# A change to a kernel

A Trainium2 kernel in Tile for eight cores. Each change is traced through the code before it is run; then its result is given, and at the end why.

## The inputs

From the reference program:

~~~python
kernel_name = 'mk_metaformer_d1_conv_nchw384_r4_bbacc4'
~~~

The reference program's inputs, by name, type and shape, before any split over the cores:

~~~text
x: bfloat16 [4, 96, 56, 56]
L0_conv_xl: bfloat16 [1]
L0_conv_qkv_w: bfloat16 [288, 96]
L0_conv_proj_w: bfloat16 [96, 96]
L0_conv_proj_b: bfloat16 [96]
L0_ffn_gate_w: bfloat16 [96, 4]
L0_ffn_gate_b: bfloat16 [4]
L0_ffn_w1: bfloat16 [4, 96, 384]
L0_ffn_b1: bfloat16 [4, 384]
L0_ffn_w2: bfloat16 [4, 384, 96]
L0_ffn_b2: bfloat16 [4, 96]
~~~

## The kernel

This version passes the check below.

~~~python
import numpy as np
import ml_dtypes
import concourse.bass as bass
import concourse.tile as tile
from concourse import mybir
from concourse.libnrt import PhysicalAddress, ArmIdentity
from concourse.replica_groups import get_dma_mask_from_physical
F32 = mybir.dt.float32
BF16 = mybir.dt.bfloat16
ALU = mybir.AluOpType
ACT = mybir.ActivationFunctionType
AX = mybir.AxisListType
C = 96
NT = 16
P = 128
NW = 49
WARM = (6, 1, 8, 2, 6, 0, 0, 4, 5, 0, 5, 3, 1, 2, 1, 0, (0, 2, 0), 0)
def input_shard_spec():
    return {"x": (("core_a", "core_b"), None, "hbm", None)}
def window0(i):
    return min(2 * (i % 4), 5)
def _consts():
    cols = {}
    parts = []
    off = 0
    def add(name, a):
        nonlocal off
        full = np.zeros((128, a.shape[1]), np.float32)
        full[: a.shape[0]] = a
        cols[name] = (off, off + a.shape[1], a.shape[0])
        off += a.shape[1]
        parts.append(full)
    add("c96", 96.0 * np.eye(96) - 1.0)
    add("ident", np.eye(128))
    add("ones", np.ones((128, 1)))
    cols["early"] = (0, off, 128)
    hd = np.arange(96) // 12
    add("hm", (hd[:, None] == np.arange(8)[None, :]).astype(np.float32))
    add("dg", (np.arange(52)[:, None] // 4 == np.arange(13)[None, :]).astype(np.float32))
    p = np.arange(P)
    mask, p7, vm = [], [], []
    for i in range(NT):
        w = 2 * (i % 4) + p // 64
        ok = (w < 7) & ((i < 12) | (p % 64 < 32))
        k = window0(i) + np.arange(12) % 4
        w = np.minimum(w, 6)[:, None]
        mask.append(np.where((k >= w) & (k <= w + 2), 0.0, -1e30))
        vm.append(ok[:, None].astype(np.float32))
        p7.append((ok[:, None] & (w == np.arange(7))) / 64.0)
    add("p7", np.concatenate(p7, 1))
    add("vm", np.concatenate(vm, 1))
    add("mask", np.concatenate(mask, 1))
    g = np.zeros((6, 9))
    g[1:6, 1:8] = 1
    add("ing", g.reshape(1, 54))
    return np.concatenate(parts, 1).astype(ml_dtypes.bfloat16), cols
def kernel(tc, ins, outs):
    nc = tc.nc
    out = outs[0]
    arr, cols = _consts()
    NCC = arr.shape[1]
    ctab = nc.inline_tensor(arr, name="consttab")
    x_d = ins["x"][0].rearrange("c h w -> c (h w)")
    by_logical = {ArmIdentity(q, n=128).logical: ArmIdentity(q, n=128).pa for q in range(128)}
    with tc.sbuf_pool(name="sb", bufs=1) as sb, tc.psum_pool(name="ps", bufs=1) as ps, (
        tc.manual_schedule(
            engines={
                mybir.EngineType.PE, mybir.EngineType.Activation, mybir.EngineType.DVE,
                mybir.EngineType.Pool,
            }
        )
    ):
        nc.scalar.preload_act_table_set("natural_log_exp_and_others")
        def bank(b, name, shape, dt=F32):
            return ps.tile(shape, dt, name=name, offset=2048 * b)
        def opened(recv):
            cm = tc.collective(
                replica_groups=[list(range(8))], shared_outs=[recv], sems=1,
                alternate_barrier_sems=True,
            )
            return cm, cm.__enter__()
        def swap(block, recv, pairs):
            cm, col = block
            (sem,) = col.sems
            for arm in tc.SwitchCoreId([mybir.EngineType.Pool], n=128):
                rank = arm.logical % 8
                peer = by_logical[arm.logical - rank + (rank ^ 1)]
                for to, of in pairs:
                    col.remote_dma(
                        to, of, remote_sem=sem, pid=peer.pnc, routing_id=peer.rid,
                        dma_engine_mask=get_dma_mask_from_physical(
                            arm.pa.phys, peer.phys
                        ),
                    )
                n = bin(get_dma_mask_from_physical(peer.phys, arm.pa.phys)).count("1")
                col.wait_inc(sem, n * len(pairs), acquire=[recv])
            cm.__exit__(None, None, None)
        sfr = sb.tile([C, 2, 7], F32, name="sfr")
        first_swap = opened(sfr[:])
        wz = sb.tile([128, 512], BF16, name="wz")
        nc.vector.memset(wz[:], 0.0)
        def warm(n, cols=512, b=7):
            w = bank(b, "warm", [128, 512])
            for _ in range(n):
                nc.tensor.matmul(
                    w[:, 0:cols], wz[:, 0:128], wz[:, 0:cols], start=True, stop=True
                )
        warm(6)
        XN = sb.tile([C, 1568], BF16, name="XN")
        cst = sb.tile([128, NCC], BF16, name="cst")
        ne = cols["early"][1]
        nc.sync.dma_start(out=XN[:, 0:784], in_=x_d[:, 0:784])
        nc.scalar.dma_start(out=XN[:, 784:], in_=x_d[:, 784:])
        nc.sync.dma_start(out=cst[:, :ne], in_=ctab[:, 0:ne])
        nc.scalar.dma_start(out=cst[:, ne:], in_=ctab[:, ne:])
        def cc(name, rows=None):
            a, b, r = cols[name]
            return cst[: (rows or r), a:b]
        qkvw = sb.tile([C, 3, C], BF16, name="qkvw")
        qv = ins["L0_conv_qkv_w"].rearrange("(h s d) c -> s h d c", s=3, d=12)
        pw = sb.tile([C, C], BF16, name="pw")
        gwt = sb.tile([C, 4], BF16, name="gwt")
        pbt = sb.tile([C, 1], BF16, name="pbt")
        gbt = sb.tile([128, 4], BF16, name="gbt")
        nc.sync.dma_start(out=gwt[:], in_=ins["L0_ffn_gate_w"][:, :])
        for s in range(3):
            nc.sync.dma_start(out=qkvw[:, s, :], in_=qv[s])
        nc.sync.dma_start(out=pw[:], in_=ins["L0_conv_proj_w"][:, :])
        nc.sync.dma_start(out=pbt[:], in_=ins["L0_conv_proj_b"].rearrange("(c o) -> c o", o=1))
        nc.sync.dma_start(
            out=gbt[:],
            in_=ins["L0_ffn_gate_b"].rearrange("(o e) -> o e", o=1).broadcast_to([128, 4]),
        )
        W1 = sb.tile([C + 1, 4, 384], BF16, name="W1")
        nc.sync.dma_start(out=W1[0:C], in_=ins["L0_ffn_w1"].rearrange("e d h -> d e h"))
        nc.sync.dma_start(
            out=W1[C : C + 1], in_=ins["L0_ffn_b1"].rearrange("(o e) h -> o e h", o=1)
        )
        W2 = sb.tile([128, 4, 3, C], BF16, name="W2")
        for e in range(4):
            nc.sync.dma_start(
                out=W2[:, e], in_=ins["L0_ffn_w2"][e].rearrange("(k p) d -> p k d", p=128)
            )
        B2 = sb.tile([65, C], BF16, name="B2")
        nc.gpsimd.memset(B2[:], 0.0)
        nc.sync.dma_start(
            out=B2[:52], in_=ins["L0_ffn_b2"][:, :].unsqueeze(0).broadcast_to([13, 4, C])
        )
        pid_sp = nc.sync.partition_id()
        pid_dve = nc.vector.partition_id()
        half = pid_dve % 2
        other = (pid_dve + 1) % 2
        def const(name, v):
            t = sb.tile([128, 1], F32, name=name)
            nc.vector.memset(t[:], v)
            return t
        eps1 = const("eps1", 1e-6)
        eps2 = const("eps2", 1e-5)
        sfp = sb.tile([C, 6, 9], BF16, name="sfp")
        nc.vector.memset(sfp[:], 0.0)
        XO = sb.tile([C, 1664], BF16, name="XO")
        AT = sb.tile([65, 1664], BF16, name="AT")
        sq2 = sb.tile([C, 1664], BF16, name="sq2")
        TT = sb.tile([C + 1, 1568], BF16, name="TT")
        nc.vector.memset(AT[:], 0.0)
        nc.gpsimd.memset(XO[:, 1568:], 0.0)
        xcs = sb.tile([P, NT, 128], BF16, name="xcs")
        xn = sb.tile([P, NT, 128], BF16, name="xn")
        sq1 = sb.tile([C, 2048], BF16, name="sq1")
        XT = sb.tile([C, 2048], BF16, name="XT")
        for t in (XT, sq1):
            nc.gpsimd.memset(
                t[:, 0:1536].rearrange("c (q y) -> c q y", y=512)[:, :, 448:512], 0.0
            )
            nc.gpsimd.memset(t[:, 1536:], 0.0)
        nc.gpsimd.memset(xcs[:, :, 96:128], 0.0)
        nc.gpsimd.memset(xn[:, :, 96:128], 0.0)
        ones = sb.tile([P, 128], BF16, name="ones")
        nc.gpsimd.memset(ones[:], 1.0)
        Sown = sb.tile([C, 7, 2, 7], F32, name="Sown")
        nc.gpsimd.memset(Sown[:], 0.0)
        Srec = sb.tile([C, 7, 2, 7], F32, name="Srec")
        nc.gpsimd.memset(Srec[:, 0:2], 0.0)
        igt = sb.tile([C, 105], BF16, name="igt")
        nc.gpsimd.memset(igt[:, 104:105], 1.0)
        Ad = sb.tile([P, 4 * 234], BF16, name="Ad")
        nc.gpsimd.memset(Ad[:], 0.0)
        nc.gpsimd.tensor_copy(igt[:, 0:96], cc("ident")[:C, :C])
        Wvm = sb.tile([C, 8, C], BF16, name="Wvm")
        nc.gpsimd.tensor_tensor(
            Wvm[:],
            qkvw[:, 2, :].unsqueeze(1).broadcast_to([C, 8, C]),
            cc("hm").unsqueeze(2).broadcast_to([C, 8, C]),
            ALU.mult,
        )
        qm = sb.tile([C, 9, 36], BF16, name="qm")
        aT = sb.tile([NW, 8, 6, 9], BF16, name="aT")
        po = sb.tile([65, 105], BF16, name="po")
        poc = sb.tile([65, C], BF16, name="poc")
        MT = sb.tile([65, 128], BF16, name="MT")
        GR = ((0, 448), (448, 896), (896, 1344), (1344, 1568))
        offs = (half * 1120, half * 224 + 448, other * 672 + 224, other * 1344)
        def windows(t, q):
            if q < 3:
                return t[:, 512 * q : 512 * q + 448]
            return t[:, 1536:1984].rearrange("c (w y) -> c w y", y=64)[:, :, 0:32]
        def by_window(ap):
            return ap.rearrange("c (r w k) -> c w r k", w=7, k=8)
        for q in range(4):
            a, b = GR[q]
            dst = windows(XT, q)
            nc.vector.tensor_copy(
                dst.rearrange("c (w r k) -> c w r k", w=7, k=8) if q < 3
                else dst.rearrange("c w (r k) -> c w r k", k=8),
                by_window(XN[:, bass.ds(offs[q], b - a)]),
            )
        rs = sb.tile([P, NT], F32, name="rs")
        lnv = sb.tile([P, NT], F32, name="lnv")
        prs = sb.tile([P, NT, 7], BF16, name="prs")
        pss = bank(5, "pss", [128, NT])
        def tiles(q):
            return range(4 * q, 4 * q + 4)
        def ssum(q):
            for i in tiles(q):
                nc.tensor.matmul(
                    pss[:, i : i + 1], sq1[:, i * P : i * P + P], cc("ones")[:C, :],
                    start=True, stop=True,
                )
        def chan(q):
            a, b = GR[q]
            pxc = bank(q % 3, "pxc", [C, 512])[:, 0 : b - a]
            if q == 3:
                pxc = pxc.rearrange("c (w y) -> c w y", w=7)
            nc.tensor.matmul(pxc, cc("c96", C), windows(XT, q), start=True, stop=True)
            nc.scalar.activation(windows(sq1, q), pxc, ACT.Square, scale=1.0 / 96.0)
        def toks(q):
            n = len(tiles(q))
            pxt = bank((3, 4, 6, 3)[q], "pxt", [128, 512])[:, 0 : 96 * n].rearrange(
                "p (t c) -> p t c", c=96
            )
            for t, i in enumerate(tiles(q)):
                nc.tensor.matmul(
                    pxt[:, t, :], XT[:, i * P : i * P + P], cc("c96", C),
                    start=True, stop=True,
                )
            dst = xcs[:, 4 * q : 4 * q + n, 0:96]
            if q == 2:
                nc.scalar.activation(dst, pxt, ACT.Copy, scale=1.0 / 96.0)
            else:
                nc.vector.tensor_scalar(dst, pxt, 1.0 / 96.0, None, ALU.mult)
        chan(0)
        chan(1)
        toks(0)
        chan(2)
        ssum(0)
        toks(1)
        chan(3)
        ssum(1)
        toks(2)
        toks(3)
        ssum(2)
        ssum(3)
        pgc = bank(1, "pgc", [C, 4])
        nc.tensor.matmul(pgc[:], cc("c96", C), gwt[:], start=True, stop=True)
        psw = bank(2, "psw", [C, 2, C])
        for s in range(2):
            nc.tensor.matmul(
                psw[:, s, :], qkvw[:, s, :], cc("ident")[:C, :C], start=True, stop=True
            )
        nc.scalar.activation(lnv[:], pss[:P], ACT.Ln, bias=eps1[:P], scale=1.0 / 96.0)
        nc.scalar.activation(rs[:], lnv[:], ACT.Exp, scale=-0.5)
        nc.scalar.copy(igt[:, 96:100], pgc[:])
        warm(WARM[0], 256)
        nc.vector.tensor_tensor(
            prs[:],
            cc("p7").rearrange("p (t k) -> p t k", k=7),
            rs[:].unsqueeze(2).broadcast_to([P, NT, 7]),
            ALU.mult,
        )
        nc.gpsimd.tensor_tensor(
            xn[:, 8:16, 0:96], xcs[:, 8:16, 0:96],
            rs[:, 8:16].unsqueeze(2).broadcast_to([P, 8, 96]), ALU.mult,
        )
        def normalize(t0, t1):
            for i in range(t0, t1):
                nc.scalar.activation(
                    xn[:, i, 0:96], xcs[:, i, 0:96], ACT.Copy, scale=rs[:, i : i + 1]
                )
        normalize(0, 3)
        psf = [bank((6, 0)[j], "psf", [128, 14]) for j in range(2)]
        for j, qs in enumerate(((3, 2), (1, 0))):
            for q in qs:
                for i in tiles(q):
                    nc.tensor.matmul(
                        psf[j][:, 7 * (q % 2) : 7 * (q % 2) + 7], xcs[:, i, :], prs[:, i, :],
                        start=(i in (12, 4)), stop=True, skip_group_check=True,
                    )
        sfs = sb.tile([C, 2, 7], F32, name="sfs")
        nc.vector.tensor_copy(sfs[:], psf[0][:C].rearrange("c (a b) -> c a b", b=7))
        swap(first_swap, sfr[:], [(sfr[:], sfs[:])])
        nc.scalar.copy(sfp[:, 1:3, 1:8], psf[1][:C].rearrange("c (a b) -> c a b", b=7))
        nc.vector.tensor_copy(sfp[:, 3, 1:8], sfs[:, 0, :])
        second_swap = opened(Srec[:, 2:7])
        normalize(3, 8)
        for t in (qm, aT, po, poc, MT):
            nc.gpsimd.memset(t[:], 0.0)
        nc.gpsimd.memset(sq2[:, 1568:], 0.0)
        nc.gpsimd.memset(TT[C : C + 1, :], 1.0)
        nc.vector.tensor_tensor(igt[:, 100:104], pgc[:], igt[:, 96:100], ALU.subtract)
        rss = sb.tile([P, NT], F32, name="rss")
        nc.vector.tensor_scalar(rss[:], rs[:], float(C) ** -0.5, None, ALU.mult)
        WV = sb.tile([C, 8, 105], BF16, name="WV")
        warm(WARM[1], 256)
        NE = 105
        E = sb.tile([P, NT, 12], F32, name="E")
        sm = sb.tile([P, NT], F32, name="sm")
        rsum = sb.tile([P, NT], F32, name="rsum")
        mx = sb.tile([P, NT], F32, name="mx")
        d = sb.tile([P, NT, 12], F32, name="d")
        HG = ((0, 8), (8, 16))
        def masks(g):
            t0, t1 = HG[g]
            pl = bank(3 + g, "pl", [128, 512])[:, 0 : 12 * (t1 - t0)]
            nc.tensor.matmul(
                pl, cc("ident")[:P, :], cc("mask")[:, 12 * t0 : 12 * t1],
                start=True, stop=True, skip_group_check=True,
            )
            return pl
        def logits(g, pl):
            t0, t1 = HG[g]
            pl3 = pl.rearrange("p (t k) -> p t k", k=12)
            for i in range(t0, t1):
                q = i // 4
                nc.tensor.matmul(
                    pl3[:, i - t0, :],
                    XT[:, i * P : i * P + P],
                    sfp[:, q : q + 3, window0(i) : window0(i) + 4],
                    start=False, stop=True, skip_group_check=True,
                )
            return pl3[:P]
        pl1 = masks(1)
        pl0 = logits(0, masks(0))
        psp = bank(0, "psp", [C, NE])
        nc.tensor.matmul(psp[:], pw[:], igt[:], start=True, stop=True)
        psb = bank(1, "psb", [1, NE])
        nc.tensor.matmul(psb[:], pbt[:], igt[:], start=True, stop=True)
        g0, g1 = (slice(a, b) for a, b in HG)
        nc.vector.tensor_reduce(mx[:, g0], pl0, AX.X, ALU.max)
        nc.vector.tensor_tensor(sfp[:, 4, 1:8], sfs[:, 1, :], sfr[:, 1, :], ALU.add)
        nc.vector.tensor_copy(sfp[:, 5, 1:8], sfr[:, 0, :])
        warm(WARM[9], 256)
        pl1 = logits(1, pl1)
        def b12(a):
            return a.unsqueeze(2).broadcast_to([P, a.shape[1], 12])
        def shift(gs, pl3):
            nc.vector.tensor_tensor(d[:, gs, :], pl3, b12(mx[:, gs]), ALU.subtract)
        def scale(gs):
            nc.vector.tensor_tensor(d[:, gs, :], d[:, gs, :], b12(rss[:, gs]), ALU.mult)
            nc.scalar.activation(E[:, gs, :], d[:, gs, :], ACT.Exp)
        band = Ad[:].rearrange("p (q y) -> p q y", y=234)[:, :, 0:224].rearrange(
            "p q (t k) -> p q t k", k=56
        )[:, :, :, 0:27].rearrange("p q t (r c) -> p q t r c", c=9)[:, :, :, :, 0:4]
        def norm_rows(q0, q1):
            for q in range(q0, q1):
                g = slice(4 * q, 4 * q + 4)
                nc.vector.tensor_tensor(
                    band[:, q],
                    E[:, g, :].rearrange("p t (r c) -> p t r c", c=4),
                    rsum[:, g].unsqueeze(2).unsqueeze(3).broadcast_to([P, 4, 3, 4]),
                    ALU.mult,
                )
        pSA = bank(5, "pSA", [128, 2, 64])
        def sums(t0, t1):
            for v in range(2):
                for i in range(t0, t1):
                    q, t = i // 4, i % 4
                    st = window0(i)
                    one = (
                        ones[:] if q < 3 and t < 3
                        else cc("vm")[:, i : i + 1].broadcast_to([P, 128])
                    )
                    nc.tensor.matmul(
                        pSA[:, v, 9 * q : 9 * q + 27].rearrange("p (r c) -> p r c", c=9)[
                            :, :, st : st + 4
                        ],
                        xn[:, i, :] if v == 0 else one,
                        band[:, q, t],
                        start=(i == 0 and v == 0), stop=True, skip_group_check=True,
                    )
        shift(g0, pl0)
        scale(g0)
        nc.vector.tensor_reduce(mx[:, g1], pl1, AX.X, ALU.max)
        wT = sb.tile([C, 2, C], BF16, name="wT")
        nc.scalar.copy(wT[:], psw[:])
        pT = sb.tile([C, NE], BF16, name="pT")
        nc.scalar.copy(pT[:], psp[:])
        pbe = sb.tile([1, NE], BF16, name="pbe")
        nc.scalar.copy(pbe[:], psb[:])
        warm(WARM[2], 256)
        pwvs = []
        for g in range(2):
            pwv = bank((2, 0)[g], "pwv", [C, 4, NE])
            for h in range(4):
                nc.tensor.matmul(
                    pwv[:, h, :], Wvm[:, 4 * g + h, :], pT[:], start=True, stop=True
                )
            pwvs.append(pwv)
        warm(WARM[15], 256)
        shift(g1, pl1)
        nc.vector.tensor_reduce(sm[:, g0], E[:, g0, :], AX.X, ALU.add)
        scale(g1)
        nc.vector.reciprocal(rsum[:, g0], sm[:, g0])
        norm_rows(0, 2)
        sums(0, 8)
        nc.vector.tensor_reduce(sm[:, g1], E[:, g1, :], AX.X, ALU.add)
        nc.vector.reciprocal(rsum[:, g1], sm[:, g1])
        warm(WARM[14], 256)
        for q in (2, 3):
            norm_rows(q, q + 1)
            sums(4 * q, 4 * q + 4)
        for g in range(2):
            nc.scalar.copy(WV[:, 4 * g : 4 * g + 4, :], pwvs[g][:])
        inner = (
            pSA[:C, :, 0:54].rearrange("c v (a b) -> c a v b", b=9)[:, 1:6, :, 1:8]
        )
        Ssend = sb.tile([C, 5, 2, 7], F32, name="Ssend")
        nc.vector.tensor_copy(Ssend[:, ::-1], inner)
        for (a, b), off in zip(GR, offs):
            nc.vector.tensor_copy(XO[:, a:b], XN[:, bass.ds(off, b - a)])
        swap(second_swap, Srec[:, 2:7], [(Srec[:, 2:7], Ssend[:])])
        nc.scalar.copy(Sown[:, 0:5, 0, :], inner[:, :, 0, :])
        nc.scalar.activation(Sown[:, 0:5, 1, :], inner[:, :, 1, :], ACT.Copy, bias=1e-12)
        B2blk = sb.tile([65, 13, C], BF16, name="B2blk")
        nc.gpsimd.tensor_tensor(
            B2blk[:],
            B2[:].unsqueeze(1).broadcast_to([65, 13, C]),
            cc("dg", 65).unsqueeze(2).broadcast_to([65, 13, C]),
            ALU.mult,
        )
        for g in range(2):
            ptr = bank((6, 0)[g], "ptr", [54, 1024], BF16)
            for t in range(8):
                i = 8 * g + t
                lo = 225 * (i // 4) + 56 * (i % 4) - window0(i)
                nc.tensor.transpose(
                    ptr[:, t * P : t * P + P], Ad[:, lo : lo + 54], cc("ident")
                )
            for q in (2 * g, 2 * g + 1):
                rows = 4 if q == 3 else 8
                nc.scalar.copy(
                    by_window(AT[:54, GR[q][0] : GR[q][1]]),
                    ptr[:, 512 * (q % 2) : 512 * (q % 2) + 448].rearrange(
                        "k (w r c) -> k w r c", w=7, c=8
                    )[:, :, 0:rows, :],
                )
        warm(WARM[4], 256)
        St = sb.tile([C, 7, 2, 7], F32, name="St")
        nc.vector.tensor_tensor(St[:], Sown[:], Srec[:], ALU.add)
        ra = sb.tile([C, 7, 7], F32, name="ra")
        nc.vector.reciprocal(ra[:], St[:, :, 1, :])
        sft = sb.tile([C, 7, 7], BF16, name="sft")
        nc.vector.tensor_tensor(sft[:], St[:, :, 0, :], ra[:], ALU.mult)
        sfl = sft[:].rearrange("c a b -> c (a b)")
        pq = bank(1, "pq", [C, 35])
        pk = bank(2, "pk", [C, NW])
        nc.tensor.matmul(pq[:], wT[:, 0, :], sfl[:, 0:35], start=True, stop=True)
        nc.tensor.matmul(pk[:], wT[:, 1, :], sfl, start=True, stop=True)
        HGR = ((0, 3), (3, 6), (6, 8))
        for h0, h1 in HGR:
            nc.vector.scalar_tensor_tensor(
                qm[:, h0:h1, 0:35],
                pq[:].unsqueeze(1).broadcast_to([C, h1 - h0, 35]),
                12.0 ** -0.5,
                cc("hm")[:, h0:h1].unsqueeze(2).broadcast_to([C, h1 - h0, 35]),
                ALU.mult, ALU.mult,
            )
        kb = sb.tile([C, NW], BF16, name="kb")
        nc.scalar.copy(kb[:], pk[:])
        VP8 = sb.tile([NW, 8, NE], BF16, name="VP8")
        def values(g):
            pvp = bank((3, 4)[g], "pvp", [NW, 4, NE])
            nc.tensor.matmul(
                pvp[:].rearrange("n h o -> n (h o)"), sfl,
                WV[:, 4 * g : 4 * g + 4, :].rearrange("c h o -> c (h o)"),
                start=True, stop=True,
            )
            return pvp
        G = 108
        pvps = [values(0)]
        plg = []
        for i in range(3):
            plg.append(bank((5, 7, 1)[i], f"plg{i}", [G, NW]))
            nc.tensor.matmul(
                plg[i][:], qm[:, 3 * i : 3 * i + 3, :].rearrange("c a b -> c (a b)"), kb[:],
                start=True, stop=True, skip_group_check=True,
            )
        pvps.append(values(1))
        warm(WARM[17], 256, 6)
        NTK = 13
        LCH = ((0, 512), (512, 1024), (1024, 1536), (1536, 1568))
        CH = ((0, 512), (512, 1024), (1024, 1344), (1344, 1568))
        TL = [(128 * t, 128) for t in range(10)] + [(1280, 64), (1344, 128), (1472, 96)]
        CT = ((0, 4), (4, 8), (8, 11), (11, 13))
        L = [bank(k, f"L{k}", [C, 512]) for k in range(3)]
        sx = bank(6, "sx", [128, 512])
        pg = sx[:, 0:117].rearrange("p (t g) -> p t g", g=9)
        pxd = sx[:C, 128:160]
        pxs = [L[0][:], L[1][:], L[2][:], pxd]
        def rewarm(n):
            for _ in range(n):
                nc.tensor.matmul(
                    sx[:, 256:512], wz[:, 0:128], wz[:, 0:256], start=False, stop=True,
                    skip_group_check=True,
                )
        def spread_heads(i):
            n = (3, 3, 2)[i]
            src = pats[i][:].rearrange("n (h m) -> n h m", m=36)[:, 0:n, 0:35].rearrange(
                "n h (a b) -> n h a b", b=7
            )
            eng = nc.vector.tensor_copy if i < 2 else nc.scalar.copy
            eng(aT[:, 3 * i : 3 * i + n, 1:6, 1:8], src)
        amx = sb.tile([G, 3], F32, name="amx")
        ae = sb.tile([G, 3, NW], F32, name="ae")
        asm = sb.tile([G, 3], F32, name="asm")
        at = sb.tile([G, 3, NW], BF16, name="at")
        pats = []
        for i in range(3):
            nc.vector.tensor_reduce(amx[:, i : i + 1], plg[i][:], AX.X, ALU.max, negate=True)
            nc.scalar.activation(
                ae[:, i, :], plg[i][:], ACT.Exp, bias=amx[:, i : i + 1],
                accum_out=asm[:, i : i + 1],
            )
        for g in range(2):
            nc.scalar.copy(VP8[:, 4 * g : 4 * g + 4, :], pvps[g][:])
        for k in (0,):
            a, b = LCH[k]
            nc.tensor.matmul(pxs[k], cc("c96", C), XO[:, a:b], start=True, stop=False)
        for i in range(3):
            nc.vector.reciprocal(asm[:, i : i + 1], asm[:, i : i + 1])
            nc.vector.tensor_scalar(
                at[:, i, :], ae[:, i, :], asm[:, i : i + 1], None, ALU.mult
            )
            if i:
                spread_heads(i - 1)
            pats.append(bank((5, 7, 3)[i], "pat", [NW, G], BF16))
            nc.tensor.transpose(pats[i][:], at[:, i, :], cc("ident")[:G, :G])
            if i == 0:
                nc.tensor.matmul(
                    pxs[2], cc("c96", C), XO[:, 1024:1536], start=True, stop=False
                )
            if i == 1:
                for t, (a, n) in enumerate(TL):
                    nc.tensor.matmul(
                        pg[:, t, :], XO[:, a : a + 128], igt[:, 96:105],
                        start=(t == 0), stop=True, skip_group_check=True,
                    )
                nc.tensor.matmul(
                    pxd, cc("c96", C), XO[:, 1536:1568], start=False, stop=True,
                    skip_group_check=True,
                )
            rewarm(WARM[16][i])
        spread_heads(2)
        ppo = bank(4, "ppo", [54, NE])
        nc.tensor.matmul(ppo[:], cc("ing"), pbe[:], start=True, stop=False)
        for h in range(8):
            if h == 6:
                nc.tensor.matmul(
                    pxs[1], cc("c96", C), XO[:, 512:1024], start=True, stop=False
                )
                rewarm(WARM[6])
            nc.tensor.matmul(
                ppo[:], aT[:, h].rearrange("n a b -> n (a b)"), VP8[:, h, :],
                start=False, stop=(h == 7),
            )
        rewarm(WARM[7])
        nc.vector.tensor_scalar(
            poc[:54], ppo[:, 0:96], 96.0, ppo[:, 104:105], ALU.mult, ALU.subtract
        )
        nc.scalar.copy(po[:54], ppo[:])
        H = [sb.tile([128, 3, 512], BF16, name=f"h{j}") for j in range(3)]
        bigs = {}
        def hidden(i, k, e):
            a, b = CH[k]
            if k < 3:
                bigs[i] = big = bank(3 * (i % 2), "big", [128, 3, 512])
            else:
                bigs[i] = big = bank(2 * (i % 2), "bigs", [128, 4, 256])[:, 0:3]
            for j in range(3):
                nc.tensor.matmul(
                    big[:, j, 0 : b - a], W1[:, e, j * 128 : (j + 1) * 128], TT[:, a:b],
                    start=True, stop=True,
                )
        def first_half(i, k, e):
            n = CH[k][1] - CH[k][0]
            if i not in bigs:
                hidden(i, k, e)
            h = H[i % 3]
            j = 1 if i == 0 else 0
            nc.scalar.activation(h[:, j:, 0:n], bigs[i][:, j:, 0:n], ACT.Gelu)
            return h
        for k in (0, 1, 2):
            a, b = LCH[k]
            nc.tensor.matmul(pxs[k], poc[:], AT[:, a:b], start=False, stop=True)
        nc.tensor.matmul(
            pxd, poc[:], AT[:, 1536:1568], start=False, stop=True, skip_group_check=True
        )
        for t, (a, n) in enumerate(TL):
            nc.tensor.matmul(
                pg[:, t, :], AT[:, a : a + 128], po[:, 96:105],
                start=False, stop=True, skip_group_check=True,
            )
        x2c = sb.tile([C, 1568], BF16, name="x2c")
        def center(k):
            a, b = LCH[k]
            nc.vector.tensor_scalar(x2c[:, a:b], pxs[k], 1.0 / 96.0, None, ALU.mult)
        ln2 = sb.tile([128, NTK], F32, name="ln2")
        rsb = sb.tile([128, NTK], BF16, name="rsb")
        rsn = sb.tile([128, NTK], F32, name="rsn")
        px5 = bank(5, "px5", [128, 512])
        pssa = bank(7, "pssa", [128, 4])
        pssb = px5[:, 0:9]
        def square(k):
            a, b = LCH[k]
            nc.scalar.activation(sq2[:, a:b], pxs[k], ACT.Square, scale=1.0 / 96.0)
        def var(t0, t1, dst):
            for t in range(t0, t1):
                a = TL[t][0]
                nc.tensor.matmul(
                    dst[:, t - t0 : t - t0 + 1], sq2[:, a : a + 128], cc("ones")[:C, :],
                    start=True, stop=True,
                )
        def rln(t0, t1, src):
            nc.scalar.activation(
                ln2[:, t0:t1], src, ACT.Ln, bias=eps2[:], scale=1.0 / 96.0
            )
        def rexp(t0, t1):
            nc.scalar.activation(rsb[:, t0:t1], ln2[:, t0:t1], ACT.Exp, scale=-0.5)
        def spread(k):
            la, lb = LCH[k]
            for t, (a, n) in enumerate(TL):
                lo, hi = max(a, la), min(a + n, lb)
                if lo < hi:
                    nc.tensor.matmul(
                        prb[k][:, lo - la : hi - la],
                        rsb[:, t : t + 1].broadcast_to([128, C]),
                        cc("ident")[:, lo - a : hi - a], start=True, stop=True,
                    )
        def t4(name):
            return sb.tile([128, NTK, 4], F32, name=name)
        def b14(a):
            return a.unsqueeze(2).broadcast_to([128, NTK, 4])
        def norm(k):
            a, b = LCH[k]
            nc.vector.tensor_tensor(TT[0:C, a:b], prb[k][:, : b - a], x2c[:, a:b], ALU.mult)
        square(0)
        center(1)
        var(0, 4, pssa)
        square(2)
        nc.vector.tensor_tensor(sq2[:, 512:1024], x2c[:, 512:1024], x2c[:, 512:1024], ALU.mult)
        rln(0, 4, pssa[:])
        square(3)
        rexp(0, 4)
        center(0)
        nc.scalar.activation(x2c[:, 1024:1536], pxs[2], ACT.Copy, scale=1.0 / 96.0)
        warm(WARM[10], 256, 3)
        prb = {k: bank((3, 7)[k], f"prb{k}", [C, 512]) for k in range(2)}
        prb[3] = px5[:C, 64:96]
        var(4, 13, pssb)
        spread(0)
        rln(4, 13, pssb)
        rexp(4, 13)
        nc.scalar.activation(rsn[:], ln2[:], ACT.Exp, scale=-0.5)
        nc.scalar.preload_act_table_set("gelu_and_others")
        norm(0)
        center(3)
        g0 = t4("g0")
        nc.vector.tensor_copy(g0[:], pg[:, :, 0:4])
        mean = sb.tile([128, NTK], F32, name="mean")
        nc.vector.tensor_scalar(mean[:], pg[:, :, 8], 1.0 / 96.0, None, ALU.mult)
        g1 = t4("g1")
        nc.vector.tensor_tensor(g1[:], pg[:, :, 4:8], g0[:], ALU.add)
        warm(WARM[8], 256, 4)
        hidden(0, 0, 0)
        spread(1)
        spread(3)
        warm(WARM[12], 256, 6)
        hidden(1, 0, 1)
        warm(WARM[13], 256, 6)
        nc.vector.scalar_tensor_tensor(
            g1[:], g1[:], 1.0 / 96.0, b14(rsn[:]), ALU.mult, ALU.mult
        )
        nc.vector.tensor_tensor(
            g1[:], g1[:], gbt[:].unsqueeze(1).broadcast_to([128, NTK, 4]), ALU.add
        )
        gm = sb.tile([128, NTK], F32, name="gm")
        nc.vector.tensor_reduce(gm[:], g1[:], AX.X, ALU.max)
        nc.vector.tensor_tensor(g1[:], g1[:], b14(gm[:]), ALU.subtract)
        th = t4("th")
        nc.scalar.activation(H[0][:, 0:1, :], bigs[0][:, 0:1, :], ACT.Gelu)
        nc.scalar.activation(th[:], g1[:], ACT.Tanh, scale=0.5)
        g2 = t4("g2")
        gm2 = sb.tile([128, NTK], F32, name="gm2")
        nc.vector.tensor_scalar(g2[:], g1[:], 0.0, -1e30, ALU.is_ge, ALU.mult)
        nc.vector.tensor_tensor(g2[:], g2[:], g1[:], ALU.add)
        rd = t4("rd")
        nc.vector.tensor_scalar(rd[:], th[:], -1.0, 1.0, ALU.mult, ALU.add)
        nc.vector.tensor_reduce(gm2[:], g2[:], AX.X, ALU.max)
        nc.vector.reciprocal(rd[:], rd[:])
        g3 = t4("g3")
        nc.vector.tensor_tensor(g3[:], g1[:], b14(gm2[:]), ALU.is_ge)
        ge = t4("ge")
        nc.vector.scalar_tensor_tensor(ge[:], th[:], 1.0, rd[:], ALU.add, ALU.mult)
        gz = sb.tile([128, NTK], F32, name="gz")
        nc.vector.tensor_reduce(gz[:], ge[:], AX.X, ALU.add)
        nc.vector.tensor_tensor(g2[:], g3[:], ge[:], ALU.mult)
        gs2 = sb.tile([128, NTK], F32, name="gs2")
        nc.vector.tensor_reduce(gs2[:], g2[:], AX.X, ALU.add)
        nc.vector.scalar_tensor_tensor(gs2[:], gz[:], 1e-9, gs2[:], ALU.mult, ALU.add)
        nc.vector.reciprocal(gs2[:], gs2[:])
        M = t4("M")
        nc.vector.tensor_tensor(M[:], g2[:], b14(gs2[:]), ALU.mult)
        Mb = sb.tile([128, NTK, 4], BF16, name="Mb")
        norm(1)
        norm(3)
        nc.vector.tensor_copy(Mb[:], M[:])
        L0 = [sb.tile([C, 4, b - a], BF16, name=f"land{g}") for g, (a, b) in enumerate(CH[:3])]
        L1 = [sb.tile([C, 4, 448], BF16, name=f"back{g}") for g in range(3)]
        LM = sb.tile([C, 4, 448], BF16, name="middle")
        def staged(k):
            return L0[k][:, 0, :] if k < 3 else LM[:, 0, 0:224]
        pieces = (
            ((0, 448, 0, 0), (448, 512, 1, 0)),
            ((0, 384, 1, 64), (384, 512, 2, 0)),
            ((0, 320, 2, 128),),
            ((0, 128, 3, 224), (128, 224, 3, 352)),
        )
        small = [1]
        def sbank(name, shape, dt=F32):
            small[0] ^= 1
            return bank(6 + small[0], name, shape, dt)
        def gate_bias():
            pmt = bank(7, "pmt", [52, 128], BF16)
            nc.tensor.transpose(pmt[:], Mb[:].rearrange("p t e -> p (t e)"), cc("ident"))
            nc.vector.tensor_copy(MT[:52], pmt[:])
        acc = {}
        def products(k, e, h, b=None):
            py = sbank("py", [128, 4, C]) if b is None else bank(b, "py", [128, 4, C])
            t0, t1 = CT[k]
            for t in range(t0, t1):
                c0 = TL[t][0] - CH[k][0]
                for j in range(3):
                    nc.tensor.matmul(
                        py[:, t - t0, :], h[:, j, c0 : c0 + 128], W2[:, e, j, :],
                        start=(j == 0), stop=(j == 2),
                    )
            return py
        def accumulate(k, e, py, last):
            if e == 0:
                acc[k] = (
                    sb.tile([128, 4, C], F32, name="acc", tag="acc", bufs=2),
                    sb.tile([128, 4, C], BF16, name="accb", tag="accb", bufs=2),
                )
            ac, acb = acc[k]
            t0, t1 = CT[k]
            for t in range(t0, t1):
                m = TL[t][1]
                u = t - t0
                gcol = M[:m, t, e : e + 1]
                prev = mean[:m, t : t + 1].broadcast_to([m, C]) if e == 0 else ac[:m, u, :]
                nc.vector.scalar_tensor_tensor(
                    (acb if last else ac)[:m, u, :], py[:m, u, :], gcol, prev,
                    ALU.mult, ALU.add,
                )
        def second_half(k, e, h, b=None):
            accumulate(k, e, products(k, e, h, b), e == 3)
        def back(pf, k, part, us=None):
            a = CH[k][0]
            t0, t1 = CT[k]
            for t in range(t0, t1):
                if us is not None and t - t0 not in us:
                    continue
                m = TL[t][1]
                c0 = TL[t][0] - a
                nc.tensor.matmul(
                    pf[:, c0 : c0 + m], part[:m, t - t0, :], cc("ident")[:m, :m],
                    start=False, stop=True, skip_group_check=True,
                )
        def biases(k, b=None):
            a = CH[k][0]
            pf = sbank("pf", [C, 512]) if b is None else bank(b, "pf", [C, 512])
            t0, t1 = CT[k]
            for t in range(t0, t1):
                m = TL[t][1]
                c0 = TL[t][0] - a
                nc.tensor.matmul(
                    pf[:, c0 : c0 + m], B2blk[:, t, :], MT[:, :m],
                    start=(t == t0), stop=True, skip_group_check=True,
                )
            return pf
        def emit(pf, k):
            a, b = CH[k]
            nc.vector.tensor_tensor(staged(k), pf[:, : b - a], x2c[:, a:b], ALU.add)
        def finish(k, b=None):
            pf = biases(k, b)
            back(pf, k, acc[k][1])
            emit(pf, k)
        steps = [(k, e) for k in range(4) for e in range(4)]
        hs = {}
        for i in range(12):
            hs[i] = first_half(i, *steps[i])
            if i == 4:
                py = products(0, 2, hs[2])
                gate_bias()
                accumulate(0, 2, py, False)
            elif i >= 2:
                second_half(*steps[i - 2], hs[i - 2])
            if i >= 3 and steps[i - 3][1] == 3:
                finish(steps[i - 3][0])
            if i == 5:
                prb[2] = sbank("prb2", [C, 512])
                spread(2)
                norm(2)
        hs[12] = first_half(12, 3, 0)
        second_half(2, 2, hs[10])
        hs[13] = first_half(13, 3, 1)
        second_half(2, 3, hs[11])
        hs[14] = first_half(14, 3, 2)
        second_half(3, 0, hs[12])
        hs[15] = first_half(15, 3, 3)
        finish(2, 4)
        pfs = []
        for u, t in enumerate(range(*CT[3])):
            pfs.append(bank((5, 1)[u], "pf", [C, 512]))
            nc.tensor.matmul(
                pfs[u][:, : TL[t][1]], B2blk[:, t, :], MT[:, : TL[t][1]],
                start=True, stop=True, skip_group_check=True,
            )
        accumulate(3, 1, products(3, 1, hs[13]), True)
        yb = sb.tile([128, 2, 2, C], BF16, name="yb")
        t0 = CT[3][0]
        ms = [TL[t][1] for t in range(*CT[3])]
        py = products(3, 2, hs[14])
        pyl = []
        for u, t in enumerate(range(*CT[3])):
            pyl.append(bank((0, 2)[u], "pyl", [128, C]))
            c0 = TL[t][0] - CH[3][0]
            for j in range(3):
                nc.tensor.matmul(
                    pyl[u][:], hs[15][:, j, c0 : c0 + 128], W2[:, 3, j, :],
                    start=(j == 0), stop=(j == 2),
                )
        def scaled(u, e, src):
            m = ms[u]
            nc.scalar.activation(
                yb[:m, e - 2, u, :], src[:m], ACT.Copy, scale=M[:m, t0 + u, e : e + 1]
            )
        scaled(0, 2, py[:, 0, :])
        scaled(0, 3, pyl[0])
        scaled(1, 2, py[:, 1, :])
        m = ms[1]
        nc.vector.tensor_scalar(
            yb[:m, 1, 1, :], pyl[1][:m], M[:m, t0 + 1, 3:4], None, ALU.mult
        )
        for u in range(2):
            t = t0 + u
            lo, m = TL[t]
            for part in (acc[3][1], yb[:, 0], yb[:, 1]):
                nc.tensor.matmul(
                    pfs[u][:, :m], part[:m, u, :], cc("ident")[:m, :m],
                    start=False, stop=True, skip_group_check=True,
                )
            c0 = lo - CH[3][0]
            nc.vector.tensor_tensor(
                staged(3)[:, c0 : c0 + m], pfs[u][:, :m], x2c[:, lo : lo + m], ALU.add
            )
        places = [t[:, 1:4] for t in L0] + [t[:] for t in L1]
        places += [LM[:, 0, 224:448], LM[:, 1:4, :]]
        def place(d, img, lo, n):
            t = L1[d] if d < 3 else LM
            return t[:, img, lo : lo + n]
        arrived = []
        for k in range(4):
            got = [L0[k][:, 1:4]] if k < 3 else [LM[:, 0, 224:448], LM[:, 1:4, :]]
            if k < 3:
                got += [L1[d][:, :, lo : lo + n1 - n0] for n0, n1, d, lo in pieces[k]]
            arrived.append(got)
        with tc.collective(
            replica_groups=[list(range(8))], shared_outs=places, sems=4
        ) as col:
            sems = col.sems
            for arm in tc.SwitchCoreId([mybir.EngineType.Pool], n=128):
                rank = arm.logical % 8
                first = arm.logical - rank
                dst = by_logical[first]
                img = rank // 2
                if rank == 0:
                    col.wait_entry_barrier(synchronizes=places)
                for k in range(4):
                    if rank == 0:
                        tot = sum(
                            bin(get_dma_mask_from_physical(
                                by_logical[first + q].phys, dst.phys)).count("1")
                            * (len(pieces[k]) if q % 2 or k == 3 else 1)
                            for q in range(1, 8)
                        )
                        col.wait_inc(sems[k], tot, acquire=arrived[k])
                        continue
                    mask = get_dma_mask_from_physical(arm.pa.phys, dst.phys)
                    if rank % 2:
                        moves = [
                            (place(d, img, lo, n1 - n0), staged(k)[:, n0:n1])
                            for n0, n1, d, lo in pieces[k]
                        ]
                    elif k < 3:
                        moves = [(L0[k][:, img, :], staged(k))]
                    else:
                        moves = [
                            (LM[:, img, n0:n1], staged(k)[:, n0:n1])
                            for n0, n1, _, _ in pieces[k]
                        ]
                    for to, of in moves:
                        col.remote_dma(
                            to, of, remote_sem=sems[k], pid=dst.pnc, routing_id=dst.rid,
                            dma_engine_mask=mask,
                        )
            o = out.rearrange("i c h w -> c i (h w)")
            def store(d, src):
                nc.sync.dma_start(
                    out=o[:, :, d : d + src.shape[2]], in_=src, cond=(pid_sp == 0)
                )
            store(0, L0[0][:])
            store(2688, L1[0][:])
            store(512, L0[1][:])
            store(2240, L1[1][:])
            store(1792, L1[2][:, :, 0:128])
            store(1024, L0[2][:])
            store(1920, L1[2][:, :, 128:448])
            store(1344, LM[:])
~~~

## The check

Each version is built for the chip and then run in the instruction-level simulator with its race detector on. The run must end, and the outputs must be finite and agree with the reference within bounds. A version can fail by a data race, a semaphore race, a deadlock, NaN or inf, wrong values, a read of memory that it has not written, or a refusal by the build. The simulator fills memory that was never written with NaN and refuses most reads of bytes that still belong to an earlier tile. Tile gives a tile its slot at its first write; tiles of one tag take their slots in the order in which the code first writes them, while other ready work may be reordered; a deadlock over slots is found when the kernel is built.

## Change 1, to the kernel above

~~~diff
--- before.py
+++ after.py
@@ -14,7 +14,7 @@
 NT = 16
 P = 128
 NW = 49
-WARM = (6, 1, 8, 2, 6, 0, 0, 4, 5, 0, 5, 3, 1, 2, 1, 0, (0, 2, 0), 0)
+WARM = (6, 1, 8, 2, 6, 2, 0, 3, 5, 0, 5, 3, 1, 2, 1, 0, (0, 0, 0), 0)
 def input_shard_spec():
     return {"x": (("core_a", "core_b"), None, "hbm", None)}
 def window0(i):
@@ -532,6 +532,7 @@
             )
         for g in range(2):
             nc.scalar.copy(VP8[:, 4 * g : 4 * g + 4, :], pvps[g][:])
+        rewarm(WARM[5])
         for k in (0,):
             a, b = LCH[k]
             nc.tensor.matmul(pxs[k], cc("c96", C), XO[:, a:b], start=True, stop=False)
@@ -563,15 +564,11 @@
         ppo = bank(4, "ppo", [54, NE])
         nc.tensor.matmul(ppo[:], cc("ing"), pbe[:], start=True, stop=False)
         for h in range(8):
-            if h == 6:
-                nc.tensor.matmul(
-                    pxs[1], cc("c96", C), XO[:, 512:1024], start=True, stop=False
-                )
-                rewarm(WARM[6])
             nc.tensor.matmul(
                 ppo[:], aT[:, h].rearrange("n a b -> n (a b)"), VP8[:, h, :],
                 start=False, stop=(h == 7),
             )
+        nc.tensor.matmul(pxs[1], cc("c96", C), XO[:, 512:1024], start=True, stop=False)
         rewarm(WARM[7])
         nc.vector.tensor_scalar(
             poc[:54], ppo[:, 0:96], 96.0, ppo[:, 104:105], ALU.mult, ALU.subtract
@@ -680,9 +677,10 @@
         g1 = t4("g1")
         nc.vector.tensor_tensor(g1[:], pg[:, :, 4:8], g0[:], ALU.add)
         warm(WARM[8], 256, 4)
+        spread(3)
+        norm(3)
         hidden(0, 0, 0)
         spread(1)
-        spread(3)
         warm(WARM[12], 256, 6)
         hidden(1, 0, 1)
         warm(WARM[13], 256, 6)
@@ -721,7 +719,6 @@
         nc.vector.tensor_tensor(M[:], g2[:], b14(gs2[:]), ALU.mult)
         Mb = sb.tile([128, NTK, 4], BF16, name="Mb")
         norm(1)
-        norm(3)
         nc.vector.tensor_copy(Mb[:], M[:])
         L0 = [sb.tile([C, 4, b - a], BF16, name=f"land{g}") for g, (a, b) in enumerate(CH[:3])]
         L1 = [sb.tile([C, 4, 448], BF16, name=f"back{g}") for g in range(3)]
~~~

### Trace

1. The diff, in order.
 - `WARM`: index 5 goes 0→2, index 7 goes 4→3, index 16 goes (0,2,0)→(0,0,0).
 - New `rewarm(WARM[5])` after the `VP8` copies: two matmuls into `sx[:, 256:512]`, bank 6.
 - The `pxs[1]` matmul (bank 1) moves from before head 6 to after the head loop; `rewarm(WARM[6])`, count 0, goes.
 - `spread(3)` (bank 5, `px5[:C, 64:96]`) moves ahead of `hidden(0, 0, 0)`.
 - `norm(3)` (DVE, writes `TT[0:C, 1536:1568]`) moves up to follow `spread(3)`.

2. Counts. Index 16 is now three zeros, so `rewarm(WARM[16][i])` emits nothing. Index 7 gives three matmuls instead of four. Indices 5 and 6 have no other visible use. `rewarm` and `sx` are defined before the new call. Closed.

3. First write of `sx`. Before, the `i == 0` rewarm had count 0, and the `pg` matmul with `start=(t == 0)` wrote `sx` first. Now `start=False` matmuls do. Can they add onto old bytes in columns 256–511? The previous written tenant of bank 6 is `ptr` for g=0, `[54, 1024]` BF16. `warm(WARM[17], 256, 6)` has count 0 and writes nothing.

4. Written bits, by quadrant. `psf[0]` in bank 6 has its flag at i=12 and M=128, so it clears all four quadrants; its fourteen outputs set columns 0–13 only. Partitions 64–127 see no later write, so columns 256–511 are clear there.
 The eight `ptr` transposes cover partitions 0–53, hence quadrants 0 and 1. The Trainium skill's PSUM page says that a 2-byte transpose clears the bank's bits whatever its flag and was not seen to set them on its own outputs. By that, columns 256–511 are clear there too.
 The first rewarm overwrites with 0 (`wz` is memset to 0.0); the second adds 0 to 0. A model that set bits for transposes would leave words 448–511 of the last one (t=7, halves 896–1023) set, and an add would touch old `ptr` bytes. That remains a residual risk, not a finding.

5. Consequence for `pg` and `pxd`. The `pg` matmul at t=0 still has `start=True`, clearing the bank's bits. `pxd` at columns 128–159, with `start=False`, then overwrites. Reads of `sx` are `pg` (0–116) and `pxd` (128–159); no line reads 256–511. The later rewarm(3) finds clear bits. Values are unaffected.

6. Does the earlier `sx` write wait in a cycle? It needs the two `ptr` g=0 copies on ScalarE into `AT`. Those precede `kb`, the exponentials and the `VP8` copies on that engine, and take their input only from the transposes. No cycle; Tile orders this bank reuse.

7. `pxs[1]`. Bank 1 held `plg2`, last read by the `ae` activation, issued earlier. `ppo` is in bank 4, so `start=True` in bank 1 clears none of its bits. `XO[:, 512:1024]` was written long before. The closing matmul `pxs[k], poc[:], AT[:, a:b]`, with `start=False`, still comes later, and no read of `pxs[1]` falls between. Closed.

8. `spread(3)`. Only tile 12 (1472, 96) meets 1536–1568, so it writes 32 columns with `ident[:, 64:96]`. It reads `rsb[:, 12]`, written by `rexp(4, 13)` above. Its `start=True` clears bank 5 bits; `pssb` was already complete and is read by `rln(4, 13, pssb)` above, with no later accumulation. Closed.

9. `norm(3)` reads `prb[3]` from step 8 and `x2c[:, 1536:1568]` from `center(3)`, earlier on VectorE. One PSUM input and one SBUF input is legal. `TT` columns 1536–1567 have no earlier reader; chunk 3's `hidden` comes much later.

10. Bank 5 reuse. `hidden(1, 0, 1)` takes banks 3–5, so it must follow the last read of `px5`. That read is `norm(3)`, now ahead of it in the code as well. `norm(3)` waits on `spread(3)`, which waits on `rexp(4, 13)`; none waits on `hidden(0)`, the gate chain or `hidden(1)`. `hidden(0)` takes banks 0–2, whose `pxs` readers (`square`, `center`, the Copy into `x2c`) all precede it. `warm(WARM[12], 256, 6)` follows the `pg` and `center(3)` reads of `sx`. No deadlock and no unordered access is seen.

11. Weighing. No fault follows from the printed lines. The riskiest new access is the `start=False` rewarm that now writes `sx` first; it closes on the `ptr` transposes leaving clear bits and on `start=(t == 0)` of `pg` resetting the bank before anything read. If that reading of transposes fails, a read of `ptr`'s old bytes would be the failure. The forecast is a pass.

Verdict before the run: it passes the check (chance of passing: 71 in 100).

### Result

The version passed the check.

## Why change 1 passed

A near version read memory that it had not written, or went out of bounds:

~~~text
concourse.bass_interp.WorkerFailure: Worker process crashed during simulation: 1 (exit code 1), 2 (exit code 1), 3 (exit code 1), 4 (exit code 1), 5 (exit code 1), 6 (exit code 1), 7 (exit code 1), 8 (exit code 1)
Worker 1 raised RuntimeError: Attempt to read data for psum tensor px5_1092 (id: 44) accessed memory that's potentially conflicting with
- pSA_602 (line 75, id: 21)
(The other workers' errors are in this exception's `raised`, and on stderr.)
~~~

From that version to this one:

~~~diff
--- before.py
+++ after.py
@@ -677,7 +677,7 @@
         g1 = t4("g1")
         nc.vector.tensor_tensor(g1[:], pg[:, :, 4:8], g0[:], ALU.add)
-        norm(3)
         warm(WARM[8], 256, 4)
         spread(3)
+        norm(3)
         hidden(0, 0, 0)
         spread(1)
~~~

The change could most easily have broken at the read of bank 5 by `norm(3)`. It reads `prb[3] = px5[:C, 64:96]`, and the only write of those columns is `spread(3)`; `var(4, 13, pssb)` writes only `px5[:, 0:9]`. In the passing version `spread(3)` stands immediately before `norm(3)`, so the VectorE read depends on the matmul that fills all 32 columns (tile 12, `ident[:, 64:96]`).

The near version differs only in placing `norm(3)` before `warm(WARM[8], 256, 4)` and `spread(3)`. Its message names a read of `px5` that conflicts with `pSA`. Columns 64 to 95 are bytes 256 to 383 of the bank. `pSA` covered 512 bytes; the later tenants `plg0` (196 bytes) and the first `pat` (216 bytes) end below byte 256, so `pSA` was the last tile there.

The deciding rule comes from the check and the message: most reads of bytes still belonging to an earlier tile are refused, this VectorE read among them. Writing another part of `px5` does not make those columns valid. In the kernel before the change, `norm(3)` came later still, after `norm(1)`, so it too followed `spread(3)`.

`hidden(1, 0, 1)` takes banks 3 to 5 only after `norm(3)` in the code. The passing version on a chip: not run.

The trace in hindsight. Steps 8 and 9 decided it: `spread(3)` writes the 32 columns, and `norm(3)` "reads `prb[3]` from step 8". Step 10 closes the reuse of bank 5 behind that read. Step 11 ranked the `start=False` rewarm as the riskiest access, while the near version shows that the order of `spread(3)` and `norm(3)` was the fragile place. The pass settles, for the simulator only, the doubt of steps 3 to 5 about old `ptr` bytes; no printed line reads `sx` columns 256 to 511.

To carry over. When a consumer is moved earlier together with its producer, check that the exact columns it reads are written before it in the code; an earlier write to another part of the same PSUM tile does not cover them.
